# A change to a kernel

A Trainium2 kernel in raw Bass. Each change is traced through the code before it is run; then its result is given, and at the end why.

## The inputs

From the reference program:

~~~python
kernel_name = 'mk_prb_d1_jaxref_r8_7cb9b8'
~~~

The reference program's inputs, by name, type and shape:

~~~text
L0_attn_x: float32 [32, 256, 128]
L0_attn_nm_w1: float32 [128, 128]
L0_attn_nm_b1: float32 [128]
L0_attn_nm_w2: float32 [128, 128]
L0_attn_nm_b2: float32 [128]
L0_attn_q_w: float32 [128, 128]
L0_attn_q_b: float32 [128]
L0_attn_k_w: float32 [128, 128]
L0_attn_k_b: float32 [128]
L0_attn_v_w: float32 [128, 128]
L0_attn_v_b: float32 [128]
L0_ffn_gate_w: float32 [16, 128]
L0_ffn_expert_bias: float32 [16]
L0_ffn_w_gate: float32 [16, 128, 128]
L0_ffn_w_up: float32 [16, 128, 128]
L0_ffn_w_down: float32 [16, 128, 128]
L0_ffn_shared_gate_w: float32 [128, 128]
L0_ffn_shared_up_w: float32 [128, 128]
L0_ffn_shared_down_w: float32 [128, 128]
~~~

## The kernel

This version passes the check below. Parts that the changes do not touch are left out, as marked.

~~~python
from contextlib import ExitStack
import concourse.bass as bass
from concourse import mybir
F32 = mybir.dt.float32
F32R = mybir.dt.float32r
BF16 = mybir.dt.bfloat16
ALU = mybir.AluOpType
ACT = mybir.ActivationFunctionType
AX = mybir.AxisListType
P = 128
SEQ = 256
SEQS = 32
T = 512
TILES = T // P
NB = T // SEQ
GROUPS = SEQS * SEQ // T
E = 16
TOPK = 8
STEPS = E + 1
HALF = 32
WIN = P + HALF
APART = 3 * P - WIN
EPS = 1e-5
ROUTE_SCALE = 2.826
SCALE = float(P) ** -0.5
MASKED = -1e30
TAKEN = -3e38
RUNS = 8
CHUNK = 4
NCHUNK = E // CHUNK
PAIRS3 = [(0, 0), (0, 1), (1, 0)]
EXPW = [(0, 1), (1, 3), (3, 7), (7, 12), (12, STEPS)]
W1, W2T, QKV, GATE = 0, P, 2 * P, 5 * P
QT, KT = 0, P
M_V, M_A, M_B, M_VEC = 0, P, 2 * P, 3 * P
B1, B2, QB, KB, VB = (5 * P + E + n for n in range(5))
PACKED = 5 * P + E + 5
LAG = 3
NH = 4
TURNED = 3
DVE_LO = (6, 8)
SPIN = 12
def hbuf(par, s):
    p = par * STEPS + s
    return NH - 1 if p == 2 * STEPS - 1 else p % (NH - 1)
def hdist(par, s):
    p = par * STEPS + s
    order = [hbuf(0, n) for n in range(2 * STEPS)]
    return next(d for d in range(1, 2 * STEPS + 1) if order[(p - d) % (2 * STEPS)] == order[p])
def layer(nc, x, x_t, watt, watt_t, expert_bias, wexp, out_t, c_dram, st_dram):
    ctx = ExitStack()
    with ctx:
        def sb(name, shape, dt=F32):
            return ctx.enter_context(nc.sbuf_tensor(name, shape, dt))
        def pb(name):
            return ctx.enter_context(nc.psum_tensor(name, [P, T], F32))
        def sem(name):
            return ctx.enter_context(nc.semaphore(name))
# ... lines 59 to 67 left out
        exp_raw = sb("exp_raw", [P, STEPS, 3 * P])
        exp_w = [sb("exp_w_hi", [P, STEPS, 3 * P], F32R), sb("exp_w_lo", [P, STEPS, 3 * P], F32R)]
# ... lines 70 to 72 left out
        xin = [sb(f"xin{i}", [P, TILES, P]) for i in range(2)]
# ... lines 74 to 78 left out
        xn = sb("xn", [P, TILES, P])
# ... lines 80 to 107 left out
        comb = sb("comb", [P, TILES, E])
        comb_t = sb("comb_t", [P, TILES * E])
        comb_b = sb("comb_b", [P, RUNS, E, T // RUNS])
        silu = [sb(f"silu{i}", [P, T]) for i in range(2)]
        silu_c = [sb(f"silu_c{i}", [P, T]) for i in range(2)]
# ... lines 113 to 116 left out
        bank = [pb(f"bank{i}") for i in range(3)]
# ... lines 118 to 120 left out
        s_expw_in = [sem(f"expw_loaded{i}") for i in range(len(EXPW))]
        s_xin = [sem(f"x_loaded{i}") for i in range(2)]
        s_xres = [sem(f"xres_loaded{i}") for i in range(2)]
        s_xt = sem("x_t_loaded")
        s_mom_st = sem("moments_stored")
        s_mom_b = sem("moments_spread")
        s_const0 = sem("const_cleared")
        s_const1 = sem("const_band_low")
        s_const = sem("const_ready")
        s_wt_in = sem("transposed_weights_loaded")
        s_merge = sem("value_weights_mm")
        s_spin = sem("spin_cleared")
        s_xn_tile = sem("xn_tile_ready")
        s_fresh_mm = sem("fresh_weights_mm")
        s_fresh = sem("fresh_weights_ready")
        s_qk_mm = sem("query_key_mm")
        s_qk = sem("query_key_ready")
        s_side_mm = sem("score_weights_side_mm")
        s_side = sem("score_weights_side_ready")
        s_score_mm = sem("score_weights_mm")
        s_row = sem("key_row_ready")
        s_attw_hi = sem("attw_hi_ready")
        s_attw = sem("attw_ready")
        s_scw_hi = sem("score_weights_hi_ready")
        s_scw = sem("score_weights_ready")
        s_vec1 = sem("bias_vectors_ready")
        s_vec2 = sem("folded_vectors_ready")
        s_gatew_hi = sem("gatew_hi_ready")
        s_gatew = sem("gatew_ready")
        s_vec3 = sem("score_bias_ready")
        s_expw_hi = sem("expw_hi_ready")
        s_expw = sem("expw_ready")
        s_expw_late = sem("expw_late_ready")
        s_g = sem("gate_prod_ready")
        s_u = sem("up_prod_ready")
        s_silu = sem("silu_ready")
        s_silu_c = sem("silu_c_ready")
        s_h = sem("h_ready")
        s_h_hi = sem("h_hi_ready")
        s_h_lo = sem("h_lo_ready")
        s_down = sem("down_done")
        s_y_out = sem("y_evacuated")
        s_stored = [sem(f"y_stored{i}") for i in range(2)]
        names = """bn aggr var_eps rstd mean centred0 centred1 xn xn_tp xn_hi xn_lo gate_mm gate_h gate_s gate_e
            gate_1 score select top8 rest weight wsum winv comb comb_t
            hid_mm hid hid_hi hid_lo q_mm q_hi q_lo hid_tp hn_hi hn_lo key_term
            mask_k sc0 sc1 nmax0 nmax1 exp0 exp1 inv0 inv1 pn0 pn1 pt0 pt1
            p0_hi p0_lo p1_hi p1_lo pv z_hi z_lo""".split()
        S = {n: sem(n) for n in names}
# ... lines 170 to 172 left out
        def program(prologue, slot, finish):
            prologue()
            for g in range(GROUPS):
                for s in range(STEPS):
                    slot(g, g % 2, s)
            finish()
        def first(g):
            return g == 0
        def when(g, s, fresh):
            return fresh if first(g) else s
        def last(g, ahead=0):
            return g >= GROUPS - 1 - ahead
        def after(g, par, s):
            return (g, par, s + 1) if s + 1 < STEPS else (g + 1, 1 - par, 0)
        def before(g, par, s, k=1):
            return (g, par, s - k) if s >= k else (g - 1, 1 - par, STEPS + s - k)
        def flat(t):
            return t[:].rearrange("p a d -> p (a d)")
# ... lines 191 to 194 left out
        def _(sp):
            def load_x(g, par):
                rows = x[g * T:(g + 1) * T, :]
                rows = rows.rearrange("(a p) d -> p a d" if g < TURNED else "(p a) d -> p a d", p=P)
                sp.dma_start(xin[par][:], rows).then_inc(s_xin[par], 16)
            def load_turned(g):
                if g == TURNED:
                    sp.wait_ge(S["xn_tp"], g)
                else:
                    sp.wait_ge(S["xn_lo"], g)
                sp.dma_start(flat(xn), x_t[:, g * T:(g + 1) * T]).then_inc(s_xt, 16)
            def spread_moments(g):
                n = g - TURNED + 1
                sp.wait_ge(S["rstd"], g + 1)
                sp.wait_ge(S["mean"], n)
                sp.dma_start(st_dram.rearrange("k (p a) -> p k a", p=P), mom[:]).then_inc(s_mom_st, 16)
                sp.wait_ge(s_mom_st, 16 * n)
                if n > 1:
                    sp.wait_ge(S["xn"], g)
                sp.dma_start(mom_b[:], st_dram.rearrange("(o k) t -> o k t", o=1).to_broadcast([P, 2, T]))\
                    .then_inc(s_mom_b, 16)
            def load_res(g, par):
                sp.dma_start(xres[par][:], x_t[:, g * T:(g + 1) * T]).then_inc(s_xres[par], 16)
            def store_y(g, par):
                sp.wait_ge(s_y_out, g + 1)
                sp.dma_start(out_t[:, g * T:(g + 1) * T], xres[par][:]).then_inc(s_stored[par], 16)
            def store_comb(g, par):
                sp.wait_ge(S["comb_t"], g + 1)
                sp.dma_start(c_dram[par], comb_t[:]).then_inc(s_comb_st[par], 16)
                sp.wait_ge(s_comb_st[par], 8 * (g + (2 - par)))
            def spread(g, par, c, fresh):
                if not fresh:
                    sp.wait_ge(s_silu_c, E * (g - 1) + CHUNK * (c + 1))
                sp.dma_start(comb_b[:, :, c * CHUNK:(c + 1) * CHUNK, :].rearrange("p l e x -> p l (e x)"),
                             c_dram[par].rearrange("(o l e) x -> o l (e x)", o=1, l=RUNS)
                             [:, :, c * CHUNK * T // RUNS:(c + 1) * CHUNK * T // RUNS]
                             .to_broadcast([P, RUNS, CHUNK * T // RUNS])).then_inc(s_comb_b[c], 16)
            def prologue():
                load_x(0, 0)
                sp.dma_start(att_raw[:], watt).then_inc(s_watt_in, 16)
                for i, (lo, hi) in enumerate(EXPW):
                    sp.dma_start(exp_raw[:, lo:hi, :], wexp[:, lo:hi, :]).then_inc(s_expw_in[i], 16)
                    if i == 0:
                        sp.dma_start(att_t[:], watt_t).then_inc(s_wt_in, 16)
                    if i == 1:
                        sp.dma_start(ebias[:], expert_bias.to_broadcast([P, E])).then_inc(s_ebias_in, 16)
                    if i == 2:
                        load_x(1, 1)
                load_res(0, 0)
                store_comb(0, 0)
                for c in range(1, NCHUNK):
                    spread(0, 0, c, True)
            def slot(g, par, s):
                if s == 3:
                    if not first(g):
                        store_y(g - 1, 1 - par)
                    if not last(g):
                        if not first(g):
                            sp.wait_ge(s_stored[1 - par], 8 * (g - 1 + (1 + par)))
                        load_res(g + 1, 1 - par)
                    if first(g):
                        sp.wait_ge(S["xn"], g + 1)
                        load_x(g + 2, par)
                    elif not last(g, 2):
                        if g + 1 < TURNED:
                            sp.wait_ge(S["xn"], g + 2)
                        else:
                            sp.wait_ge(S["bn"], g + 2)
                        load_x(g + 3, 1 - par)
                if s == 5 and TURNED <= g + 2 < GROUPS:
                    load_turned(g + 2)
                if s == 8:
                    if first(g):
                        sp.wait_ge(S["xn"], g + 2)
                        load_x(g + 3, 1 - par)
                    if TURNED <= g + 2 < GROUPS:
                        spread_moments(g + 2)
                if s == 13 and not last(g):
                    store_comb(g + 1, 1 - par)
                    for c in range(NCHUNK):
                        spread(g + 1, 1 - par, c, False)
            def finish():
                store_y(GROUPS - 1, (GROUPS - 1) % 2)
                sp.wait_ge(s_stored[0], 16 * GROUPS // 2)
                sp.wait_ge(s_stored[1], 16 * GROUPS // 2)
            program(prologue, slot, finish)
        @block.tensor
        def _(pe):
            mm = nc.tensor.matmul
            def project(dst, w, parts):
                for n, (a, b) in enumerate(PAIRS3):
                    done = mm(dst[:], att_w[a][:, w, :], parts[b][:], start=n == 0, stop=n == 2)
                return done
            def turn(dst, src):
                for a in range(TILES):
                    done = nc.tensor.transpose(dst[:, a * P:(a + 1) * P], src[:, a * P:(a + 1) * P], ident[:])
                return done
# ... lines 292 to 319 left out
                return done
            def value_proj(g):
                pe.wait_ge(S["z_lo"], g + 1)
                for a, b in PAIRS3:
                    mm(ps_y[:], att_w[a][:, 2, :], z_t[b][:], start=False, stop=False, skip_group_check=True)
            def gate_proj(g, par, s):
                step = g * STEPS + s
                i = (par + s) % 2
                if first(g):
                    late = sum(e <= s for e in DVE_LO)
                    if s in DVE_LO:
                        pe.wait_ge(s_expw_late, late)
                    else:
                        pe.wait_ge(s_expw, s + 1 - late)
                if not first(g) or s >= 2:
                    pe.wait_ge(s_silu, step - 1)
                for n, (a, b) in enumerate(PAIRS3):
                    done = mm(ps_g[i][:], exp_w[a][:, s, 0:P], xn_t[par][b][:], start=n == 0, stop=n == 2)
                done.then_inc(s_g, 1)
            def up_proj(g, par, s):
                step = g * STEPS + s
                i = (par + s) % 2
                if not first(g) or s >= 2:
                    pe.wait_ge(s_h_lo, step - 1)
                for n, (a, b) in enumerate(PAIRS3):
                    done = mm(ps_u[i][:], exp_w[a][:, s, P:2 * P], xn_t[par][b][:], start=n == 0, stop=n == 2)
                done.then_inc(s_u, 1)
            def down(g, par, s):
# ... lines 348 to 363 left out
            def hid_turn(g):
                pe.wait_ge(S["hid_lo"], g + 1)
                turn(bank[0], hid).then_inc(S["hid_tp"], 1)
            def spin(times):
                for _ in range(times):
                    mm(ps_u[1][:], spin_in[:, 0:P], spin_in[:], start=True, stop=True)
            def fresh_weights(e, dst):
                places = dst[:].rearrange("p (j a t) -> p a j t", j=4, a=TILES)
                for a in range(TILES):
                    done = nc.tensor.transpose(places[:, a, :, :],
                                               comb[:, a, e:e + 1].to_broadcast([P, P]), ident[:])
                done.then_inc(s_fresh_mm, 1)
            def score_weights():
                w2t = att_raw[:, W2T:W2T + P]
                pe.wait_ge(s_side, 1)
                pe.wait_ge(s_vec2, 1)
                mm(ps_y[:, M_A:M_A + P], w2t, chain[:, 1, :], start=True, stop=True)
                mm(ps_y[:, M_VEC + 7:M_VEC + 8], w2t, vecs[:, 4:5], start=True, stop=True)
                mm(ps_y[:, M_B:M_B + P], vecs[:, 5:6].to_broadcast([P, P]), w2t, start=True, stop=True)\
                    .then_inc(s_score_mm, 1)
            def fresh_att(s):
                if s == 1:
                    pe.wait_ge(S["comb"], 1)
                    fresh_weights(0, bank[1])
                    pe.wait_ge(s_attw, 1)
                    fresh_weights(1, bank[2])
                    score_weights()
                if s == 2:
                    pe.wait_ge(s_fresh, 1)
                    fresh_weights(2, bank[1])
                    pe.wait_ge(s_fresh, 2)
                    fresh_weights(3, bank[2])
                if s == 3:
                    hid_turn(0)
                    pe.wait_ge(s_scw, 1)
                    pe.wait_ge(s_row, 1)
                    pe.wait_ge(s_fresh, 3)
                    q_proj(0)
            def prologue():
                w2t = att_raw[:, W2T:W2T + P]
                pe.wait_ge(s_spin, 1)
                spin(SPIN)
                pe.wait_ge(s_const, 1)
                for a in range(TILES):
                    if a < TILES - 1:
                        pe.wait_ge(s_xn_tile, a + 1)
                    else:
                        pe.wait_ge(S["xn"], 1)
                    done = nc.tensor.transpose(bank[1][:, a * P:(a + 1) * P], xn[:, a, :], ident[:])
                done.then_inc(S["xn_tp"], 1)
                pe.wait_ge(s_watt_in, 16)
                mm(bank[2][:, M_V:M_V + P], w2t, att_raw[:, QKV + 2 * P:QKV + 3 * P], start=True, stop=True)
                for n in range(3):
                    done = mm(bank[2][:, M_VEC + n:M_VEC + n + 1], att_raw[:, QKV + n * P:QKV + (n + 1) * P],
                              att_raw[:, B2:B2 + 1], start=True, stop=True)
                done.then_inc(s_merge, 1)
                pe.wait_ge(s_wt_in, 16)
                mm(ps_y[:, M_A:M_A + P], att_t[:, KT:KT + P], att_t[:, QT:QT + P], start=True, stop=True)\
                    .then_inc(s_qk_mm, 1)
                pe.wait_ge(s_gatew, 1)
                pe.wait_ge(S["xn_lo"], 1)
                gate(0)
                pe.wait_ge(s_qk, 1)
                pe.wait_ge(s_vec1, 1)
                side = ps_u[1]
                mm(side[:, M_B:M_B + P], chain[:, 0, :], w2t, start=True, stop=True)
                mm(side[:, M_VEC + 4:M_VEC + 5], att_t[:, KT:KT + P], vecs[:, 0:1], start=True, stop=True)
                mm(side[:, M_VEC + 5:M_VEC + 6], att_t[:, QT:QT + P], vecs[:, 3:4], start=True, stop=True)
                mm(side[:, M_VEC + 6:M_VEC + 7], vecs[:, 0:1].to_broadcast([P, P]), vecs[:, 1:2],
                   start=True, stop=True).then_inc(s_side_mm, 1)
            def att_early(g, par, s):
                more = not last(g)
                if first(g):
                    fresh_att(s)
                if s == when(g, 1, 5) and g + 1 < TURNED:
                    pe.wait_ge(S["xn"], g + 2)
                    pe.wait_ge(S["q_lo"], g + 1)
                    turn(bank[1], flat(xn)).then_inc(S["xn_tp"], 1)
                if s == when(g, 3, 5):
                    if first(g):
                        pe.wait_ge(s_fresh, CHUNK)
                    else:
                        pe.wait_ge(S["z_lo"], g)
                    pe.wait_ge(S["q_lo"], g + 1)
                    scores(0)
                if s == when(g, 4, 7) and more:
                    pe.wait_ge(S["xn_lo"], g + 2)
                    pe.wait_ge(S["hn_lo"], g + 1)
                    pe.wait_ge(S["key_term"], 2 * g + 2)
                    gate(1 - par)
# ... lines 454 to 472 left out
            def slot(g, par, s):
                if first(g) and s == 0:
                    gate_proj(g, par, s)
                    pe.wait_ge(s_attw, 1)
                    hid_proj(0, 0)
                if not (last(g) and s == STEPS - 1):
                    gate_proj(*after(g, par, s))
                att_early(g, par, s)
                if not first(g) or s >= LAG:
                    down(*before(g, par, s, LAG))
                att_late(g, par, s)
                up_proj(g, par, s)
                if s == when(g, 7, 10):
                    pe.wait_ge(S["pn0"], g + 1)
                    turn_probs(0)
                    if not last(g):
                        hid_proj(g + 1, 1 - par)
            def finish():
                value_proj(GROUPS - 1)
                for s in range(STEPS - LAG, STEPS):
                    down(GROUPS - 1, (GROUPS - 1) % 2, s)
            program(prologue, slot, finish)
        @block.scalar
        def _(act):
            A = nc.scalar.activation
            def expw_hi(s):
                for i, (lo, hi) in enumerate(EXPW):
                    if s == lo:
                        act.wait_ge(s_expw_in[i], 16)
                A(exp_w[0][:, s, :], exp_raw[:, s, :], ACT.Copy).then_inc(s_expw_hi, 1)
            def xn_hi(g, par):
                if g < TURNED:
                    act.wait_ge(S["xn_tp"], g + 1)
                else:
                    act.wait_ge(S["xn"], g + 1)
                A(xn_t[par][0][:], bank[1][:] if g < TURNED else flat(xn), ACT.Copy).then_inc(S["xn_hi"], 1)
            def gate_exp(g):
                act.wait_ge(S["gate_s"], g + 1)
                A(flat(gate_e), flat(gate_s), ACT.Exp, scale=-1.0).then_inc(S["gate_e"], 1)
            def hid_relu(g):
                act.wait_ge(S["hid_mm"], g + 1)
                A(hid[:], bank[0][:], ACT.Relu, bias=att_raw[:, B1:B1 + 1]).then_inc(S["hid"], 1)
                A(hid_t[0][:], bank[0][:], ACT.Relu, bias=att_raw[:, B1:B1 + 1]).then_inc(S["hid_hi"], 1)
            def q_hi(g):
                if first(g):
                    act.wait_ge(s_vec3, 1)
                act.wait_ge(S["q_mm"], g + 1)
                A(q_t[0][:], bank[1][:], ACT.Identity, bias=vecs[:, 7:8]).then_inc(S["q_hi"], 1)
            def hid_n_hi(g):
                act.wait_ge(S["hid_tp"], g + 1)
                A(flat(hid_n[0]), bank[0][:], ACT.Copy).then_inc(S["hn_hi"], 1)
            def z_hi(g):
                act.wait_ge(S["pv"], g + 1)
                A(z_t[0][:], bank[2][:], ACT.Copy).then_inc(S["z_hi"], 1)
            def prob_exp(g, seq):
                act.wait_ge(S[f"nmax{seq}"], g + 1)
                for t in range(2):
                    n = 2 * seq + t
                    done = A(prob[:, n, :], prob[:, n, :], ACT.Exp, scale=-1.0,
                             bias=neg_max[:, n:n + 1], accum_out=row_sum[:, n:n + 1])
                done.then_inc(S[f"exp{seq}"], 1)
            def prob_hi(g, seq):
                act.wait_ge(S[f"pt{seq}"], g + 1)
                A(p_t[0][:, seq, :, 0:WIN], windows(score_bank[seq]), ACT.Copy).then_inc(S[f"p{seq}_hi"], 1)
            def gate_silu(g, par, s):
                i = (par + s) % 2
                act.wait_ge(s_g, g * STEPS + s + 1)
                A(silu[i][:], ps_g[i][:], ACT.Silu).then_inc(s_silu, 1)
            def h_hi(g, par, s):
                step = g * STEPS + s
                d = hdist(par, s)
                act.wait_ge(s_h, step + 1)
                if not first(g) or s >= d:
                    act.wait_ge(s_down, step - d + 1)
                A(h_t[hbuf(par, s)][0][:], ps_u[(par + s) % 2][:], ACT.Copy).then_inc(s_h_hi, 1)
            def prologue():
                act.wait_ge(s_watt_in, 16)
                A(gate_w[:, :, 0:E], gate_raw, ACT.Copy).then_inc(s_gatew_hi, 1)
                A(att_w[0][:, 0, :], att_raw[:, W1:W1 + P], ACT.Copy)
                xn_hi(0, 0)
                act.wait_ge(s_merge, 1)
                A(att_w[0][:, 2, :], bank[2][:, M_V:M_V + P], ACT.Copy).then_inc(s_attw_hi, 1)
                act.wait_ge(s_qk_mm, 1)
                A(chain[:, 0, :], ps_y[:, M_A:M_A + P], ACT.Copy, scale=SCALE).then_inc(s_qk, 1)
                for s in range(0, 2):
                    expw_hi(s)
                gate_exp(0)
                expw_hi(2)
            def score_weights():
                act.wait_ge(s_score_mm, 1)
                A(att_w[0][:, 1, :], ps_y[:, M_A:M_A + P], ACT.Copy).then_inc(s_scw_hi, 1)
                A(key_row[:], ps_y[:, M_B:M_B + P], ACT.Copy).then_inc(s_row, 1)
            def fresh_weights(e, src):
                act.wait_ge(s_fresh_mm, e + 1)
                A(comb_b[:, :, e, :], src[:].rearrange("p (l x) -> p l x", l=RUNS), ACT.Copy).then_inc(s_fresh, 1)
            def fresh_att(s):
                if s == 0:
                    expw_hi(3)
                if s == 1:
                    fresh_weights(1, bank[2])
                    score_weights()
                    expw_hi(5)
                    hid_relu(0)
                if s == 2:
                    fresh_weights(2, bank[1])
                    fresh_weights(3, bank[2])
                    expw_hi(6)
                if s == 3:
                    q_hi(0)
                    hid_n_hi(0)
                    expw_hi(7)
                if s == 4:
                    expw_hi(8)
                if s == 5:
                    expw_hi(9)
                    expw_hi(10)
                if s == 6:
                    expw_hi(11)
                if s == 7:
                    expw_hi(12)
                if 9 <= s <= 12:
                    expw_hi(s + 4)
            def att(g, par, s):
                more = not last(g)
                if first(g):
                    fresh_att(s)
                elif s == 0:
                    hid_n_hi(g)
                if s == when(g, 1, 5) and more:
                    xn_hi(g + 1, 1 - par)
                if s == when(g, 5, 8):
                    if more:
                        gate_exp(g + 1)
                    prob_exp(g, 0)
                if s == when(g, 7, 10):
                    prob_hi(g, 0)
                if s == when(g, 9, 12):
                    prob_hi(g, 1)
                if s == 13 and more:
                    hid_relu(g + 1)
                if s == 15:
                    z_hi(g)
                    if more:
                        q_hi(g + 1)
            def slot(g, par, s):
                if first(g) and s == 0:
                    gate_silu(g, par, s)
                    act.wait_ge(s_side_mm, 1)
                    A(chain[:, 1, :], ps_u[1][:, M_B:M_B + P], ACT.Copy).then_inc(s_side, 1)
                else:
                    h_hi(*before(g, par, s))
                if s == when(g, 6, 9):
                    prob_exp(g, 1)
                if first(g) and s == 1:
                    fresh_weights(0, bank[1])
                    expw_hi(4)
                if not (last(g) and s == STEPS - 1):
                    gate_silu(*after(g, par, s))
                att(g, par, s)
            def finish():
                h_hi(GROUPS - 1, (GROUPS - 1) % 2, STEPS - 1)
            program(prologue, slot, finish)
        @block.vector
        def _(dve):
            V = nc.vector
            def expw_lo(s):
                dve.wait_ge(s_expw_hi, s + 1)
                V.tensor_tensor(exp_w[1][:, s, :], exp_raw[:, s, :], exp_w[0][:, s, :].bitcast(F32),
                                ALU.subtract).then_inc(s_expw_late, 1)
            def moments(g, par):
                dve.wait_ge(s_xin[par], 8 * (g + (2 - par)))
                for a in range(TILES):
                    done = V.bn_stats(stats[:, a, :], xin[par][:, a, :])
                done.then_inc(S["bn"], 1)
            def variance(g):
                dve.wait_ge(S["bn"], g + 1)
                for a in range(TILES):
                    done = V.bn_aggr(mv[:, a, :], stats[:, a, :])
                done.then_inc(S["aggr"], 1)
                dve.wait_ge(S["aggr"], g + 1)
                if g > TURNED:
                    dve.wait_ge(S["rstd"], g)
                V.tensor_scalar(var_eps[:], mv[:, :, 1], EPS, None, ALU.add).then_inc(S["var_eps"], 1)
                if g >= TURNED:
                    n = g - TURNED
                    if n > 0:
                        dve.wait_ge(s_mom_st, 16 * n)
                    V.tensor_copy(mom[:, 0, :], mv[:, :, 0]).then_inc(S["mean"], 1)
            def normalise(g, par):
                dve.wait_ge(S["rstd"], g + 1)
                for a in range(TILES):
                    done = V.tensor_scalar(xn[:, a, :], xin[par][:, a, :], mv[:, a, 0:1],
                                           rstd[:, a:a + 1], ALU.subtract, ALU.mult)
                    if first(g) and a < TILES - 1:
                        done.then_inc(s_xn_tile, 1)
                done.then_inc(S["xn"], 1)
            def xn_lo(g, par):
                dve.wait_ge(S["xn_hi"], g + 1)
# ... lines 671 to 704 left out
            def route_sum(g):
                dve.wait_ge(S["rest"], g + 1)
                V.scalar_tensor_tensor(out=weight[:], in0=rest[:], scalar=TAKEN, in1=score[:],
                                       op0=ALU.is_equal, op1=ALU.mult).then_inc(S["weight"], 1)
                dve.wait_ge(S["weight"], g + 1)
                V.tensor_reduce(wsum[:], weight[:], AX.X, ALU.add).then_inc(S["wsum"], 1)
            def route_weights(g, par):
# ... lines 712 to 714 left out
                V.scalar_tensor_tensor(out=comb[:], in0=weight[:], scalar=ROUTE_SCALE,
                                       in1=winv[:].rearrange("p (a o) -> p a o", o=1)
                                       .to_broadcast([P, TILES, E]),
                                       op0=ALU.mult, op1=ALU.mult).then_inc(S["comb"], 1)
                dve.wait_ge(S["comb"], g + 1)
                if not first(g):
                    dve.wait_ge(s_comb_st[1 - par], 8 * (g - 1 + (1 + par)))
# ... lines 722 to 725 left out
            def hid_lo(g):
                dve.wait_ge(S["hid"], g + 1)
                dve.wait_ge(S["hid_hi"], g + 1)
                V.tensor_tensor(hid_t[1][:], hid[:], hid_t[0][:].bitcast(F32), ALU.subtract)\
                    .then_inc(S["hid_lo"], 1)
            def q_lo(g):
                dve.wait_ge(S["q_hi"], g + 1)
                V.scalar_tensor_tensor(out=q_t[1][:], in0=bank[1][:], scalar=vecs[:, 7:8],
                                       in1=q_t[0][:].bitcast(F32), op0=ALU.add, op1=ALU.subtract)\
                    .then_inc(S["q_lo"], 1)
# ... lines 736 to 748 left out
            def z_lo(g):
                dve.wait_ge(S["z_hi"], g + 1)
                V.tensor_tensor(z_t[1][:], bank[2][:], z_t[0][:].bitcast(F32), ALU.subtract).then_inc(S["z_lo"], 1)
            def prologue():
                V.memset(spin_in[:].bitcast(F32), 0.0).then_inc(s_spin, 1)
                V.memset(prob_n[:], 0.0)
                V.memset(p_t[0][:, :, 0, WIN:SEQ].bitcast(F32), 0.0)
                moments(0, 0)
                variance(0)
                dve.wait_ge(s_gatew_hi, 1)
                V.tensor_tensor(gate_w[:, :, E:2 * E], gate_raw, gate_w[:, :, 0:E].bitcast(F32),
                                ALU.subtract).then_inc(s_gatew, 1)
                normalise(0, 0)
                xn_lo(0, 0)
                dve.wait_ge(s_attw_hi, 1)
                V.tensor_scalar(vecs[:, 0:1], bank[2][:, M_VEC:M_VEC + 1], att_raw[:, QB:QB + 1], SCALE,
                                ALU.add, ALU.mult)
                V.tensor_scalar(vecs[:, 3:4], bank[2][:, M_VEC + 1:M_VEC + 2], att_raw[:, KB:KB + 1], SCALE,
                                ALU.add, ALU.mult)
                V.tensor_tensor(vecs[:, 1:3], bank[2][:, M_VEC + 1:M_VEC + 3], att_raw[:, KB:VB + 1], ALU.add)\
                    .then_inc(s_vec1, 1)
                V.tensor_tensor(att_w[1][:, 0, :], att_raw[:, W1:W1 + P], att_w[0][:, 0, :].bitcast(F32),
                                ALU.subtract)
                V.tensor_tensor(att_w[1][:, 2, :], bank[2][:, M_V:M_V + P], att_w[0][:, 2, :].bitcast(F32),
                                ALU.subtract).then_inc(s_attw, 1)
                gate_sum(0)
                route_scores(0)
                route_max(0)
                route_match(0)
                route_sum(0)
                route_weights(0, 0)
                dve.wait_ge(s_side, 1)
                V.tensor_copy(vecs[:, 4:7], ps_u[1][:, M_VEC + 4:M_VEC + 7]).then_inc(s_vec2, 1)
            def score_weights():
                dve.wait_ge(s_row, 1)
                dve.wait_ge(s_scw_hi, 1)
                V.tensor_copy(vecs[:, 7:8], ps_y[:, M_VEC + 7:M_VEC + 8]).then_inc(s_vec3, 1)
                V.tensor_tensor(att_w[1][:, 1, :], ps_y[:, M_A:M_A + P], att_w[0][:, 1, :].bitcast(F32),
                                ALU.subtract).then_inc(s_scw, 1)
            def finish_group(g, par):
                dve.wait_ge(s_down, (g + 1) * STEPS)
                dve.wait_ge(s_xres[par], 8 * (g + (2 - par)))
                V.scalar_tensor_tensor(out=xres[par][:], in0=ps_y[:], scalar=vecs[:, 2:3], in1=xres[par][:],
                                       op0=ALU.add, op1=ALU.add).then_inc(s_y_out, 1)
            def row_max(g, seq):
                dve.wait_ge(S[f"sc{seq}"], g + 1)
                dve.wait_ge(S["mask_k"], 2 * g + seq + 1)
                for t in range(2):
                    n = 2 * seq + t
                    done = V.tensor_tensor_reduce(
                        out=prob[:, n, :], in0=score_bank[seq][:, t * SEQ:t * SEQ + WIN], in1=mask_k[:, n, :],
                        scale=-1.0, scalar=-TAKEN, op0=ALU.add, op1=ALU.min, accum_out=neg_max[:, n:n + 1])
                done.then_inc(S[f"nmax{seq}"], 1)
# ... lines 802 to 811 left out
            def prob_lo(g, seq):
                dve.wait_ge(S[f"p{seq}_hi"], g + 1)
                V.tensor_tensor(p_t[1][:, seq, :, :], windows(score_bank[seq]),
                                p_t[0][:, seq, :, 0:WIN].bitcast(F32), ALU.subtract).then_inc(S[f"p{seq}_lo"], 1)
            def att(g, par, s):
                more = not last(g)
                more2 = not last(g, 1)
                if first(g):
                    fresh_att(s)
                if s == when(g, 0, 3) and g + 1 < TURNED:
                    normalise(g + 1, 1 - par)
                if s == when(g, 1, 4):
                    hid_n_lo(g)
                if s == when(g, 1, 5):
                    key_terms(g, 0)
                if s == when(g, 2, 5):
                    key_terms(g, 1)
                if s == when(g, 3, 6) and more:
                    xn_lo(g + 1, 1 - par)
                if s == when(g, 4, 7):
                    row_max(g, 0)
                if s == when(g, 5, 8) and more:
                    gate_sum(g + 1)
                if s == when(g, 6, 9):
                    normalise_probs(g, 0)
                if s == when(g, 7, 10) and more:
                    route_scores(g + 1)
                if s == when(g, 8, 11):
                    normalise_probs(g, 1)
                if s == when(g, 8, 10) and more:
                    route_max(g + 1)
                if s == when(g, 9, 12):
                    prob_lo(g, 0)
                if s == when(g, 9, 11) and more:
                    route_match(g + 1)
                if s == when(g, 10, 13):
                    prob_lo(g, 1)
                if s == when(g, 10, 11) and more:
                    route_sum(g + 1)
                if s == when(g, 11, 12) and more:
                    route_weights(g + 1, 1 - par)
                if g == TURNED - 2:
                    if s == 4:
                        moments(g + 2, par)
                    if s == 5:
                        variance(g + 2)
                if s == 12 and TURNED < g + 3 < GROUPS:
                    moments(g + 3, 1 - par)
                if s == 13:
                    if first(g):
                        moments(g + 2, par)
                    elif g + 3 < GROUPS:
                        variance(g + 3)
                if s == 14:
                    if first(g):
                        variance(g + 2)
                    if more:
                        hid_lo(g + 1)
                if s == 16:
                    z_lo(g)
                    if more:
                        q_lo(g + 1)
            def fresh_att(s):
                if s == 1:
                    moments(1, 1)
                    score_weights()
                    variance(1)
                if s == 2:
                    hid_lo(0)
                if s == 3:
                    expw_lo(6)
                if s == 4:
                    q_lo(0)
                if s == 6:
                    expw_lo(8)
            def h_prod(g, par, s):
                step = g * STEPS + s
                i = (par + s) % 2
                dve.wait_ge(s_u, step + 1)
                if s == 0:
                    dve.wait_ge(s_silu, step + 1)
                else:
                    dve.wait_ge(s_silu_c, g * E + s)
                src = silu[i] if s == 0 else silu_c[i]
                V.tensor_tensor(ps_u[i][:], src[:], ps_u[i][:], ALU.mult).then_inc(s_h, 1)
            def h_lo(g, par, s):
                step = g * STEPS + s
                t = h_t[hbuf(par, s)]
                dve.wait_ge(s_h_hi, step + 1)
                V.tensor_tensor(t[1][:], ps_u[(par + s) % 2][:], t[0][:].bitcast(F32), ALU.subtract)\
                    .then_inc(s_h_lo, 1)
            def slot(g, par, s):
                some = not first(g) or s > 0
                if s == 3 and not first(g):
                    finish_group(g - 1, 1 - par)
                if s == when(g, 6, 9):
                    row_max(g, 1)
                if some:
                    h_prod(*before(g, par, s))
                att(g, par, s)
                if some:
                    h_lo(*before(g, par, s))
            def finish():
                h_prod(GROUPS - 1, (GROUPS - 1) % 2, STEPS - 1)
                h_lo(GROUPS - 1, (GROUPS - 1) % 2, STEPS - 1)
                finish_group(GROUPS - 1, (GROUPS - 1) % 2)
            program(prologue, slot, finish)
        @block.gpsimd
        def _(pool):
            G = nc.gpsimd
            def expw_lo(s):
                pool.wait_ge(s_expw_hi, s + 1)
                G.tensor_tensor(exp_w[1][:, s, :], exp_raw[:, s, :], exp_w[0][:, s, :].bitcast(F32),
                                ALU.subtract).then_inc(s_expw, 1)
            def inverse_std(g):
                pool.wait_ge(S["var_eps"], g + 1)
                if g > TURNED:
                    pool.wait_ge(s_mom_st, 16 * (g - TURNED))
                dst = rstd[:] if g < TURNED else mom[:, 1, :]
                G.tensor_tensor(dst, var_eps[:], power[:], ALU.pow).then_inc(S["rstd"], 1)
            def centre(g, half):
                n = g - TURNED + 1
                if half == 0:
                    pool.wait_ge(s_xt, 16 * n)
                    pool.wait_ge(s_mom_b, 16 * n)
                c = slice(half * T // 2, (half + 1) * T // 2)
                G.tensor_tensor(flat(xn)[:, c], flat(xn)[:, c], mom_b[:, 0, c], ALU.subtract)\
                    .then_inc(S[f"centred{half}"], 1)
            def normalise(g):
                n = g - TURNED + 1
                pool.wait_ge(S["centred0"], n)
                pool.wait_ge(S["centred1"], n)
                G.tensor_tensor(flat(xn), flat(xn), mom_b[:, 1, :], ALU.mult).then_inc(S["xn"], 1)
            def prologue():
                G.memset(power[:], -0.5)
                G.memset(ident[:], 0.0)
                G.memset(mask[:], 0.0).then_inc(s_const0, 1)
                pool.wait_ge(s_const0, 1)
                G.affine_select(out=ident[:], in_=ident[:], compare_op=ALU.not_equal, fill=1.0, base=0,
                                pattern=[[-1, P]], channel_multiplier=1)
                for t in range(2):
                    done = G.affine_select(out=mask[:, t, :], in_=mask[:, t, :], compare_op=ALU.is_ge,
                                           fill=MASKED, base=HALF * (1 - t), pattern=[[1, WIN]],
                                           channel_multiplier=-1)
                done.then_inc(s_const1, 1)
                pool.wait_ge(s_const1, 1)
                for t in range(2):
                    done = G.affine_select(out=mask[:, t, :], in_=mask[:, t, :], compare_op=ALU.is_ge,
                                           fill=MASKED, base=HALF * (1 + t), pattern=[[-1, WIN]],
                                           channel_multiplier=1)
                done.then_inc(s_const, 1)
                inverse_std(0)
                for s in range(4):
                    expw_lo(s)
            def mask_terms(g, seq):
                pool.wait_ge(S["key_term"], 2 * g + seq + 1)
                for t in range(2):
                    n = 2 * seq + t
                    done = G.tensor_scalar(mask_k[:, n, :], mask[:, t, :], key_term[:, n:n + 1], None, ALU.add)
                done.then_inc(S["mask_k"], 1)
            def slot(g, par, s):
                g1, par1, s1 = after(g, par, s)
                if first(g) and s in (1, 2):
                    expw_lo(s + 3)
                if first(g) and s == 2:
                    inverse_std(1)
                if first(g) and 6 <= s <= 13:
                    expw_lo(s + 3)
                if s1 > 0:
                    i = (par1 + s1) % 2
                    if first(g1) and s1 <= CHUNK:
                        pool.wait_ge(s_fresh, s1)
                    elif (s1 - 1) % CHUNK == 0:
                        c = (s1 - 1) // CHUNK
                        pool.wait_ge(s_comb_b[c], 16 * (g1 + (c > 0)))
                    pool.wait_ge(s_silu, g1 * STEPS + s1 + 1)
                    G.tensor_tensor(silu_c[i][:].rearrange("p (l x) -> p l x", l=RUNS),
                                    silu[i][:].rearrange("p (l x) -> p l x", l=RUNS),
                                    comb_b[:, :, s1 - 1, :], ALU.mult).then_inc(s_silu_c, 1)
                elif not last(g, 1):
                    if g + 2 < TURNED:
                        inverse_std(g + 2)
                    else:
                        normalise(g + 2)
                if TURNED <= g + 2 < GROUPS:
                    if s == 7:
                        inverse_std(g + 2)
                    if s == 14:
                        centre(g + 2, 0)
                    if s == 15:
                        centre(g + 2, 1)
                if s == when(g, 2, 5):
                    mask_terms(g, 0)
                if s == when(g, 3, 6):
                    mask_terms(g, 1)
                if first(g) and s == 4:
                    expw_lo(7)
            def finish():
                pass
            program(prologue, slot, finish)
def kernel(**inputs):
    import numpy as np
    import concourse.bacc as bacc
    from concourse.bass_utils import run_bass_kernel_spmd
    a = {k: np.asarray(v) for k, v in inputs.items()}
    x = a["L0_attn_x"].reshape(SEQS * SEQ, P)
# ... lines 1018 to 1032 left out
    args = [nc.dram_tensor(n, v.shape, F32, kind="ExternalInput").ap() for n, v in arrays.items()]
    out_t = nc.dram_tensor("out_t", (P, SEQS * SEQ), F32, kind="ExternalOutput").ap()
    c_dram = nc.dram_tensor("c_dram", (2, P, T * E // P), F32, kind="Internal").ap()
    st_dram = nc.dram_tensor("st_dram", (2, T), F32, kind="Internal").ap()
# ... lines 1037 to 1040 left out
~~~

## The check

Each version is built for the chip and then run in the instruction-level simulator with its race detector on. The run must end, and the outputs must be finite and agree with the reference within bounds. A version can fail by a data race, a semaphore race, a deadlock, NaN or inf, wrong values, a read of memory that it has not written, or a refusal by the build. The simulator fills memory that was never written with NaN and refuses most reads of bytes that still belong to an earlier tile.

## Change 1, to the kernel above

~~~diff
--- before.py
+++ after.py
@@ -29,7 +29,7 @@
 CHUNK = 4
 NCHUNK = E // CHUNK
 PAIRS3 = [(0, 0), (0, 1), (1, 0)]
-EXPW = [(0, 1), (1, 3), (3, 7), (7, 12), (12, STEPS)]
+EXPW = [(0, 1), (1, 3), (3, 5), (5, 9), (9, 13), (13, STEPS)]
 W1, W2T, QKV, GATE = 0, P, 2 * P, 5 * P
 QT, KT = 0, P
 M_V, M_A, M_B, M_VEC = 0, P, 2 * P, 3 * P
@@ -38,7 +38,6 @@
 LAG = 3
 NH = 4
 TURNED = 3
-DVE_LO = (6, 8)
 SPIN = 12
 def hbuf(par, s):
     p = par * STEPS + s
@@ -132,7 +131,6 @@
         s_spin = sem("spin_cleared")
         s_xn_tile = sem("xn_tile_ready")
         s_fresh_mm = sem("fresh_weights_mm")
-        s_fresh = sem("fresh_weights_ready")
         s_qk_mm = sem("query_key_mm")
         s_qk = sem("query_key_ready")
         s_side_mm = sem("score_weights_side_mm")
@@ -150,7 +148,7 @@
         s_vec3 = sem("score_bias_ready")
         s_expw_hi = sem("expw_hi_ready")
         s_expw = sem("expw_ready")
-        s_expw_late = sem("expw_late_ready")
+        s_x0 = sem("x_first_half_loaded")
         s_g = sem("gate_prod_ready")
         s_u = sem("up_prod_ready")
         s_silu = sem("silu_ready")
@@ -230,7 +228,10 @@
                              [:, :, c * CHUNK * T // RUNS:(c + 1) * CHUNK * T // RUNS]
                              .to_broadcast([P, RUNS, CHUNK * T // RUNS])).then_inc(s_comb_b[c], 16)
             def prologue():
-                load_x(0, 0)
+                for half, s_half in enumerate((s_x0, s_xin[0])):
+                    tiles = slice(half * TILES // 2, (half + 1) * TILES // 2)
+                    sp.dma_start(xin[0][:, tiles, :], x[0:T, :].rearrange("(a p) d -> p a d", p=P)[:, tiles, :])\
+                        .then_inc(s_half, 16)
                 sp.dma_start(att_raw[:], watt).then_inc(s_watt_in, 16)
                 for i, (lo, hi) in enumerate(EXPW):
                     sp.dma_start(exp_raw[:, lo:hi, :], wexp[:, lo:hi, :]).then_inc(s_expw_in[i], 16)
@@ -326,11 +327,7 @@
                 step = g * STEPS + s
                 i = (par + s) % 2
                 if first(g):
-                    late = sum(e <= s for e in DVE_LO)
-                    if s in DVE_LO:
-                        pe.wait_ge(s_expw_late, late)
-                    else:
-                        pe.wait_ge(s_expw, s + 1 - late)
+                    pe.wait_ge(s_expw, s + 1)
                 if not first(g) or s >= 2:
                     pe.wait_ge(s_silu, step - 1)
                 for n, (a, b) in enumerate(PAIRS3):
@@ -389,15 +386,15 @@
                     fresh_weights(1, bank[2])
                     score_weights()
                 if s == 2:
-                    pe.wait_ge(s_fresh, 1)
+                    pe.wait_ge(s_silu_c, 1)
                     fresh_weights(2, bank[1])
-                    pe.wait_ge(s_fresh, 2)
+                if s == 3:
+                    pe.wait_ge(s_silu_c, 2)
                     fresh_weights(3, bank[2])
-                if s == 3:
                     hid_turn(0)
                     pe.wait_ge(s_scw, 1)
                     pe.wait_ge(s_row, 1)
-                    pe.wait_ge(s_fresh, 3)
+                    pe.wait_ge(s_silu_c, 3)
                     q_proj(0)
             def prologue():
                 w2t = att_raw[:, W2T:W2T + P]
@@ -441,7 +438,7 @@
                     turn(bank[1], flat(xn)).then_inc(S["xn_tp"], 1)
                 if s == when(g, 3, 5):
                     if first(g):
-                        pe.wait_ge(s_fresh, CHUNK)
+                        pe.wait_ge(s_silu_c, CHUNK)
                     else:
                         pe.wait_ge(S["z_lo"], g)
                     pe.wait_ge(S["q_lo"], g + 1)
@@ -549,49 +546,46 @@
                 act.wait_ge(s_watt_in, 16)
                 A(gate_w[:, :, 0:E], gate_raw, ACT.Copy).then_inc(s_gatew_hi, 1)
                 A(att_w[0][:, 0, :], att_raw[:, W1:W1 + P], ACT.Copy)
+                expw_hi(0)
                 xn_hi(0, 0)
+                expw_hi(1)
+                expw_hi(2)
                 act.wait_ge(s_merge, 1)
                 A(att_w[0][:, 2, :], bank[2][:, M_V:M_V + P], ACT.Copy).then_inc(s_attw_hi, 1)
                 act.wait_ge(s_qk_mm, 1)
                 A(chain[:, 0, :], ps_y[:, M_A:M_A + P], ACT.Copy, scale=SCALE).then_inc(s_qk, 1)
-                for s in range(0, 2):
-                    expw_hi(s)
                 gate_exp(0)
-                expw_hi(2)
+                expw_hi(3)
+                expw_hi(4)
             def score_weights():
                 act.wait_ge(s_score_mm, 1)
                 A(att_w[0][:, 1, :], ps_y[:, M_A:M_A + P], ACT.Copy).then_inc(s_scw_hi, 1)
                 A(key_row[:], ps_y[:, M_B:M_B + P], ACT.Copy).then_inc(s_row, 1)
-            def fresh_weights(e, src):
-                act.wait_ge(s_fresh_mm, e + 1)
-                A(comb_b[:, :, e, :], src[:].rearrange("p (l x) -> p l x", l=RUNS), ACT.Copy).then_inc(s_fresh, 1)
             def fresh_att(s):
                 if s == 0:
-                    expw_hi(3)
+                    expw_hi(5)
+                    expw_hi(6)
                 if s == 1:
-                    fresh_weights(1, bank[2])
-                    score_weights()
-                    expw_hi(5)
                     hid_relu(0)
                 if s == 2:
-                    fresh_weights(2, bank[1])
-                    fresh_weights(3, bank[2])
-                    expw_hi(6)
+                    score_weights()
+                    expw_hi(7)
+                    expw_hi(8)
                 if s == 3:
                     q_hi(0)
                     hid_n_hi(0)
-                    expw_hi(7)
-                if s == 4:
-                    expw_hi(8)
-                if s == 5:
                     expw_hi(9)
                     expw_hi(10)
+                if s == 4:
+                    expw_hi(11)
+                    expw_hi(12)
+                if s == 5:
+                    expw_hi(13)
                 if s == 6:
-                    expw_hi(11)
+                    expw_hi(14)
+                    expw_hi(15)
                 if s == 7:
-                    expw_hi(12)
-                if 9 <= s <= 12:
-                    expw_hi(s + 4)
+                    expw_hi(16)
             def att(g, par, s):
                 more = not last(g)
                 if first(g):
@@ -623,9 +617,6 @@
                     h_hi(*before(g, par, s))
                 if s == when(g, 6, 9):
                     prob_exp(g, 1)
-                if first(g) and s == 1:
-                    fresh_weights(0, bank[1])
-                    expw_hi(4)
                 if not (last(g) and s == STEPS - 1):
                     gate_silu(*after(g, par, s))
                 att(g, par, s)
@@ -635,13 +626,14 @@
         @block.vector
         def _(dve):
             V = nc.vector
-            def expw_lo(s):
-                dve.wait_ge(s_expw_hi, s + 1)
-                V.tensor_tensor(exp_w[1][:, s, :], exp_raw[:, s, :], exp_w[0][:, s, :].bitcast(F32),
-                                ALU.subtract).then_inc(s_expw_late, 1)
             def moments(g, par):
-                dve.wait_ge(s_xin[par], 8 * (g + (2 - par)))
+                if first(g):
+                    dve.wait_ge(s_x0, 16)
+                else:
+                    dve.wait_ge(s_xin[par], 8 * (g + (2 - par)))
                 for a in range(TILES):
+                    if first(g) and a == TILES // 2:
+                        dve.wait_ge(s_xin[par], 16)
                     done = V.bn_stats(stats[:, a, :], xin[par][:, a, :])
                 done.then_inc(S["bn"], 1)
             def variance(g):
@@ -872,18 +864,18 @@
                     if more:
                         q_lo(g + 1)
             def fresh_att(s):
-                if s == 1:
-                    moments(1, 1)
-                    score_weights()
-                    variance(1)
+                if 1 <= s <= CHUNK:
+                    fresh_silu_c(s)
                 if s == 2:
                     hid_lo(0)
-                if s == 3:
-                    expw_lo(6)
+                    variance(1)
                 if s == 4:
                     q_lo(0)
-                if s == 6:
-                    expw_lo(8)
+            def fresh_silu_c(s):
+                i = s % 2
+                dve.wait_ge(s_silu, s + 1)
+                dve.wait_ge(s_fresh_mm, s)
+                V.tensor_tensor(silu_c[i][:], silu[i][:], bank[1 + (s - 1) % 2][:], ALU.mult).then_inc(s_silu_c, 1)
             def h_prod(g, par, s):
                 step = g * STEPS + s
                 i = (par + s) % 2
@@ -906,11 +898,15 @@
                     finish_group(g - 1, 1 - par)
                 if s == when(g, 6, 9):
                     row_max(g, 1)
+                if first(g) and s == 3:
+                    score_weights()
                 if some:
                     h_prod(*before(g, par, s))
                 att(g, par, s)
                 if some:
                     h_lo(*before(g, par, s))
+                if first(g) and s == 1:
+                    moments(1, 1)
             def finish():
                 h_prod(GROUPS - 1, (GROUPS - 1) % 2, STEPS - 1)
                 h_lo(GROUPS - 1, (GROUPS - 1) % 2, STEPS - 1)
@@ -961,8 +957,23 @@
                                            channel_multiplier=1)
                 done.then_inc(s_const, 1)
                 inverse_std(0)
-                for s in range(4):
+                pool.wait_ge(S["xn"], 1)
+                for s in range(0, 3):
                     expw_lo(s)
+                pool.wait_ge(S["comb"], 1)
+                for s in range(3, 7):
+                    expw_lo(s)
+            def fresh_att(s):
+                if s == 2:
+                    inverse_std(1)
+                if s == 3:
+                    expw_lo(7)
+                    expw_lo(8)
+                if s == 4:
+                    expw_lo(9)
+                    expw_lo(10)
+                if 5 <= s <= 10:
+                    expw_lo(s + 6)
             def mask_terms(g, seq):
                 pool.wait_ge(S["key_term"], 2 * g + seq + 1)
                 for t in range(2):
@@ -971,17 +982,13 @@
                 done.then_inc(S["mask_k"], 1)
             def slot(g, par, s):
                 g1, par1, s1 = after(g, par, s)
-                if first(g) and s in (1, 2):
-                    expw_lo(s + 3)
-                if first(g) and s == 2:
-                    inverse_std(1)
-                if first(g) and 6 <= s <= 13:
-                    expw_lo(s + 3)
-                if s1 > 0:
+                if first(g):
+                    fresh_att(s)
+                if first(g1) and s1 <= CHUNK:
+                    pass
+                elif s1 > 0:
                     i = (par1 + s1) % 2
-                    if first(g1) and s1 <= CHUNK:
-                        pool.wait_ge(s_fresh, s1)
-                    elif (s1 - 1) % CHUNK == 0:
+                    if (s1 - 1) % CHUNK == 0:
                         c = (s1 - 1) // CHUNK
                         pool.wait_ge(s_comb_b[c], 16 * (g1 + (c > 0)))
                     pool.wait_ge(s_silu, g1 * STEPS + s1 + 1)
@@ -1004,8 +1011,6 @@
                     mask_terms(g, 0)
                 if s == when(g, 3, 6):
                     mask_terms(g, 1)
-                if first(g) and s == 4:
-                    expw_lo(7)
             def finish():
                 pass
             program(prologue, slot, finish)
~~~

### Trace

1. The hunks in order.
   - EXPW gets six ranges, and DVE_LO, `s_fresh` and `s_expw_late` go. `s_x0` is new.
   - The first x load is split over `s_x0` and `s_xin[0]`.
   - `gate_proj` waits on `s_expw` alone.
   - PE `fresh_att` and the `scores(0)` wait move to `s_silu_c`; `fresh_weights(3, ...)` moves to slot 3.
   - ACT reorders `expw_hi` and drops the `comb_b` copies.
   - DVE drops `expw_lo`, splits the wait in `moments`, and adds `fresh_silu_c` (reads `silu`, bank 1 or 2; writes `silu_c`; increments `s_silu_c`). `score_weights`, `moments(1, 1)` and `variance(1)` move.
   - Pool does every `expw_lo` and skips the products for s1 = 1..4 of group 0.

2. Weight loading. The range starts are 0, 1, 3, 5, 9, 13. `expw_hi` waits at `s == lo` and runs 0 to 16 in ascending order: 0..4 in the prologue, 5 and 6 in slot 0, 7 and 8 in slot 2, 9 and 10 in slot 3, 11 and 12 in slot 4, 13 in slot 5, 14 and 15 in slot 6, 16 in slot 7. The semaphore list is sized by `len(EXPW)`, so six exist. Each range is waited on before its first row is read.

3. Do the low parts arrive before the matmuls that need them? Pool does 0..6 in its prologue, 7 and 8 in slot 3, 9 and 10 in slot 4, then s + 6 for slots 5..10, ending at 16. `s_expw` therefore counts rows in order, and `pe.wait_ge(s_expw, s + 1)` names the right row. Row 11 is needed in PE slot 10 and made in Pool slot 5. Row 16 is needed in PE slot 15 and made in Pool slot 10.

4. The split of x. `moments(0, 0)` waits `s_x0` at 16, reads tiles 0 and 1, then waits `s_xin[0]` at 16 before tile 2. `s_xin[0]` still gets 16 for group 0, so group 2's wait 8 * (2 + 2) = 32 keeps its meaning. The two DMAs use separate semaphores.

5. Is the new product legal and numerically the same? The removed copy took bank column l * 64 + x into `comb_b[:, l, e, x]`, and Pool multiplied it with `silu` viewed the same way. `V.tensor_tensor(silu_c[i][:], silu[i][:], bank[1 + (s - 1) % 2][:], ALU.mult)` pairs the same columns. It has one PSUM input, all fp32; the Trainium skill's PSUM page allows a VectorE instruction at most one PSUM tensor input, which holds. `comb_b` chunk 0 has no reader in group 0, and group 1's `spread` writes it before the wait on `s_comb_b[0]` at 16.

6. Could the first slots deadlock?
   - DVE slot 1: `h_prod(0)` needs `s_u` 1 from PE slot 0, and `fresh_silu_c(1)` needs `s_silu` 2 from ACT slot 0 and `s_fresh_mm` 1 from PE slot 1.
   - PE slot 2 waits `s_silu_c` 1, which that gives.
   - PE slot 3 waits 2 (DVE slot 2), then `hid_lo` (DVE slot 2), `s_scw` (DVE slot 3, fed by ACT slot 2), then 3 (DVE slot 3, needing `s_silu` 4 from ACT slot 2 and `s_fresh_mm` 3 from PE slot 2).
   - DVE slot 4 needs `s_u` 4, from the end of PE slot 3, then `s_silu` 5 (ACT slot 3) and `s_fresh_mm` 4 (PE slot 3).
   - `inverse_std(1)` in Pool slot 2 is fed by `variance(1)` in DVE slot 2, and `normalise(1)` follows in DVE slot 3.

   No cycle appears in the printed lines; parts of `att_early`, `att_late`, `down`, `normalise_probs` and `q_proj` are left out.

7. Bank reuse for the first three products. Bank 1 is rewritten by `fresh_weights(2, ...)` after `s_silu_c` 1, bank 2 by `fresh_weights(3, ...)` after 2, and bank 1 by `q_proj` after 3. These hold if counts 1, 2 and 3 can come only from DVE.

8. `s_silu_c` now has two incrementing engines: DVE for products 1..4 and Pool from product 5. When can Pool make its first increment? In Pool slot 4, s1 = 5: it waits `s_comb_b[1]` at 16 and `s_silu` at 0 + 5 + 1 = 6, then increments. Before that it runs `expw_lo(9)` and `expw_lo(10)`, which need only `s_expw_hi` 10 and 11 from ACT slot 3.

9. What precedes `s_silu` 6? That is `gate_silu(5)`, in ACT slot 4 after `h_hi(3)`. `h_hi(3)` waits `s_h` 4, raised by `h_prod(3)`, which waited `s_silu_c` 3. So counts 1..3 are safely DVE's, closing step 7. On DVE, slot 4 runs `h_prod(3)` first and `fresh_silu_c(4)` afterwards inside `att`, so `s_h` 4 does not cover the fourth product.

10. Does the PE side of `gate_silu(5)` cover it? `s_g` 6 comes from `gate_proj(5)`, at the head of PE slot 4, which waits `s_expw` 6 and `s_silu` 4. PE's last earlier `s_silu_c` wait is 3, in slot 3. `pe.wait_ge(s_silu_c, CHUNK)` sits under `s == when(g, 3, 5)`, which in group 0 is slot 5. `s_comb_b[1]` follows `comb_t`, written in the DVE prologue. No printed chain orders DVE's fourth increment before Pool's first.

11. Who waits for exactly 4? `h_prod(4)` does, through `dve.wait_ge(s_silu_c, g * E + s)`, and so does PE slot 5 before `scores(0)`. If DVE's fourth product stays behind, for example on `s_fresh_mm` 4 or in its pipe, three DVE increments plus Pool's one reach 4. The wait then passes without `silu_c[0]` being written. For `h_prod(4)` queue order does not help: the skill's VectorE page says a same-engine read after write still needs its semaphore. On PE the `q_lo` wait ahead of `turn` in slot 5 comes first, and `q_lo(0)` follows product 4 on DVE, so its `s_silu_c` wait is already met by DVE's four increments.

12. The remaining data accesses. Pool's product 5 writes `silu_c[1]`, whose reader `h_prod(3)` finished under `s_h` 4. `gate_silu(5)` overwrites `silu[1]`, whose reader, product 3, is under count 3. `up_proj(1)` overwrites `ps_u[1]` only after `s_vec2`. These close.

13. Weighing. The deadlock and addressing suspicions close. The unordered pair of increments on `s_silu_c` stands on every schedule as a missing order, although usual timing lets DVE come first and the values would probably be right. The race detector should report the wait for 4, which either Pool's or DVE's increment can meet, before any data fault shows. The forecast is a semaphore race in group 0, around slots 4 and 5.

Verdict before the run: it fails with a semaphore race (chance of passing: 21 in 100).

### Result

The version failed with a semaphore race.

~~~text
SemaphoreRace: DVE (I-6638) waits for semaphore $144 silu_c_ready >= 4, which can be met by DVE (I-6629) (incremented it to 4) and also by Pool (I-9396) (incremented it to 5): on hardware the wait may pass after either.
~~~

## Trying a fix

Steps 8 to 11 found it: semaphore $144's increment to 4 is `fresh_silu_c(4)`, its increment to 5 is Pool's product 5, and DVE's waiter is `h_prod(4)`. Pool needs a count of `CHUNK` before product 5; that one place also covers the PE and SP waits for 4.

~~~diff
--- before.py
+++ after.py
@@ -989,4 +989,6 @@
                 elif s1 > 0:
                     i = (par1 + s1) % 2
+                    if first(g1) and s1 == CHUNK + 1:
+                        pool.wait_ge(s_silu_c, CHUNK)
                     if (s1 - 1) % CHUNK == 0:
                         c = (s1 - 1) // CHUNK
~~~

Only DVE can supply the first four counts, so Pool's increments now follow every increment that a wait for 4 counts. A new deadlock is the main risk: DVE's product 4 needs `s_u` 4, `s_silu` 5 and `s_fresh_mm` 4, and the printed lines lead none of these back to Pool's product 5. Pool's rows for the early gates precede the wait. A hidden fault in omitted lines remains possible, but passing is likely. Chance of passing: 88 in 100.

The patched version passed the check.

The run confirms that Pool's wait for `CHUNK` removes the reported race and that the check then passes; the patched version was not run on a chip. The patch cures the fault: DVE's four increments precede Pool's first. It gives up Pool starting product 5, and the work queued behind it, before DVE's fourth product has completed.

## Why change 1 failed

For a wait for at least a count, an increment that the wait did not count is safe if ordered after that wait or after the increments it counted; no printed chain ordered Pool's increment for product 5 after either. In the first kernel Pool alone incremented `s_silu_c`.

Chip harm is unclear, since the version was not run on a chip. On DVE's stream `q_lo(0)`, `hid_n_lo(0)` and `h_lo(3)` stand between product 4 and `h_prod(4)`. The Trainium skill's VectorE page measured one intervening operation removing stale reads, which is no proof here.

The trace in hindsight. The forecast before the first run was right. Steps 8 to 10 decided it.

Step 11 is false in part. It imagines the fourth product held "on `s_fresh_mm` 4" while Pool increments. PE raises that count in slot 3, ahead of `gate_proj(5)` in slot 4, whose `s_g` 6 Pool's product 5 needs; and DVE's wait for it stands ahead of `h_prod(4)` on the same stream. "For `h_prod(4)` queue order does not help" holds for the product's completion only: `h_prod(4)` cannot start before product 4 is issued.

The same step does not list the SP wait in `spread(1, 1, 0, False)`, which is also 16 * 0 + 4 * 1 = 4; the patched version orders it too. Step 6 rests partly on left-out lines, as it says. The first result settles the missing order, not the values; the patched version's pass covers its own values.

To carry over. When a change gives a counting semaphore a second incrementing engine, check for each wait that every increment it does not count is ordered after the wait or after the increments it counts; a chain that covers all but one of the counted increments is not enough.
